# A change to a kernel

A Trainium2 kernel in raw Bass. Each change is traced through the code before it is run; then its result is given, and at the end why.

## The inputs

From the reference program:

~~~python
kernel_name = 'mk_decoder_preln_d1_seqx_r8_d22f24'
~~~

The reference program's inputs, by name, type and shape:

~~~text
x: float32 [16, 128, 256]
ctx_1024: float32 [16, 128, 128]
fside_BxSx2_0: float32 [16, 128, 2]
L0_attn_q_w: float32 [256, 256]
L0_attn_q_b: float32 [256]
L0_attn_k_w: float32 [16, 256]
L0_attn_k_b: float32 [16]
L0_attn_v_w: float32 [16, 256]
L0_attn_v_b: float32 [16]
L0_attn_o_w: float32 [256, 256]
L0_attn_o_b: float32 [256]
L0_xattn_Wq: float32 [256, 256]
L0_xattn_Wkv: float32 [128, 512]
L0_xattn_Wout: float32 [256, 256]
L0_xattn_bout: float32 [256]
L0_ffn_router_w: float32 [16, 256]
L0_ffn_w_gate: float32 [16, 256, 176]
L0_ffn_w_up: float32 [16, 256, 176]
L0_ffn_w_down: float32 [16, 176, 256]
L0_ffn_sh_gate: float32 [256, 704]
L0_ffn_sh_up: float32 [256, 704]
L0_ffn_sh_down: float32 [704, 256]
L0_ffn_sh_gate_w: float32 [256, 1]
~~~

## The kernel

This version passes the check below. Parts that the changes do not touch are left out, as marked.

~~~python
from contextlib import ExitStack
import concourse.bass as bass
from concourse import mybir
F32 = mybir.dt.float32
F32R = mybir.dt.float32r
BF16 = mybir.dt.bfloat16
ALU = mybir.AluOpType
ACT = mybir.ActivationFunctionType
AX = mybir.AxisListType
P = 128
NB = 16
D = 256
KC = D // P
# ... lines 14 to 22 left out
VW = 32
# ... lines 24 to 27 left out
TOK = NB * P
TT = 512
NT = TOK // TT
CA, CB = 5, 6
CG = CA + CB
UG = CG * NT
NG = 2
NU = NG * UG + CB * NT
RAW = CB * P
# ... lines 37 to 42 left out
def need(eng, sem, value):
    if isinstance(value, int) and value <= 0:
        return
    eng.wait_ge(sem, value)
def valid(j, c, n):
    return not isinstance(j, int) or 0 <= 4 * j + c < n
def cap(value, most):
    return min(value, most) if isinstance(value, int) else value
def steps(eng, step, first, enter, looped, last):
    for c in range(first, enter):
        step(0, c)
    with eng.Fori(0, looped) as j:
# ... lines 55 to 58 left out
def prepare(nc, io, g, tmp):
    def sb(name, shape, dt=F32):
        return tmp.enter_context(nc.sbuf_tensor(name, shape, dt))
    def sem(name):
        return tmp.enter_context(nc.semaphore(name))
    qo_nat = sb("qo_nat", [P, 2, KC, D])
    kvr_nat = sb("kvr_nat", [NE + 1, 3, D])
    bias_row = sb("bias_row", [1, D + 96])
    qb_dh = sb("qb_dh", [1, D])
    one = sb("one", [1, 1])
    wq_nat = sb("wq_nat", [P, KC, D])
# ... lines 70 to 73 left out
    x, s1, mid, acc = g["x"], g["s1"], g["mid"], g["acc"]
    ident, nident, identb = g["ident"], g["nident"], g["identb"]
# ... lines 76 to 80 left out
    with nc.Block() as block:
        @block.sync
        def _(sp):
# ... lines 84 to 91 left out
            sp.dma_start(g["ob"][:, 0, :], io["o_b"].rearrange("(a n) -> a n", a=1).partition_broadcast(P)).then_inc(ob_in, 16)
            sp.dma_start(g["ob"][:, 1, :], io["bout"].rearrange("(a n) -> a n", a=1).partition_broadcast(P)).then_inc(ob_in, 16)
            sp.wait_ge(ob_in, 32)
        @block.scalar
        def _(act):
            act.wait_ge(rows_zero, 1)
            act.dma_start(bias_row[:, 0:D], io["q_b"].rearrange("(a n) -> a n", a=1)).then_inc(row_in, 16)
            for r in range(3):
                act.dma_start(bias_row[:, D + 32 * r:D + 32 * r + HD_A], io["k_b"].rearrange("(a n) -> a n", a=1)).then_inc(row_in, 16)
# ... lines 101 to 110 left out
        def _(pool):
            nc.gpsimd.memset(bias_row[:], 0.0).then_inc(rows_zero, 1)
            nc.gpsimd.memset(ident[:], 0.0).then_inc(cleared, 1)
# ... lines 114 to 117 left out
            for t, v in ((ident, 1.0), (nident, -1.0)):
# ... lines 119 to 125 left out
            nc.gpsimd.tensor_copy(identb[:], ident[:]).then_inc(built, 1)
# ... lines 127 to 132 left out
        def _(dve):
# ... lines 134 to 138 left out
            parts = ident[:].rearrange("p (g w) -> p g w", g=4)
            nc.vector.tensor_copy(gather, parts[:, :, 0:HD_B + 1])
            nc.vector.tensor_reduce(g["of_head"][:], ident[:].rearrange("p (r i) -> p i r", i=4), AX.X, ALU.add)
            dve.wait_ge(row_in, 80)
            nc.vector.tensor_copy(qb_dh[:].rearrange("p (d h) -> p h d", h=UH), bias_row[:, 0:D].rearrange("p (h d) -> p h d", d=HD_A)).then_inc(turned_row, 1)
# ... lines 144 to 149 left out
            nc.vector.tensor_scalar(af[:, 1, :], af[:, 0, :], 3.141592653589793 / 2, None, ALU.add).then_inc(turned, 1)
            dve.wait_ge(turned, 3)
            nc.vector.tensor_scalar(turns[:], af, 1 / (2 * 3.141592653589793), ROUND, ALU.mult, ALU.add).then_inc(turned, 1)
# ... lines 153 to 155 left out
            a1, t1 = (v.rearrange("p s b f -> p (s b f)") if v is not turns else v for v in (ang[:], turns))
            tf = turns[:].rearrange("p s n -> p (s n)")
            nc.vector.scalar_tensor_tensor(a1, tf, -TWO_PI_HI, a1, ALU.mult, ALU.add).then_inc(turned, 1)
            dve.wait_ge(turned, 6)
            nc.vector.scalar_tensor_tensor(a1, tf, -TWO_PI_LO, a1, ALU.mult, ALU.add).then_inc(consts, 1)
# ... lines 161 to 170 left out
            for k in range(KC):
                for r in range(2):
                    nc.vector.tensor_copy(g["wqT"][:, k, :].rearrange("p (d h) -> p h d", h=UH)[:, 8 * r:8 * r + 8, :],
                                          s1[:, 0, P * (2 * k + r):P * (2 * k + r) + P].rearrange("p (h d) -> p h d", d=HD_A)).then_inc(wT_out, 1)
            dve.wait_ge(wT_done, 2)
            nc.vector.tensor_copy(g["woT"][:].rearrange("p k n -> p (k n)"), s1[:, 1, :]).then_inc(wT_out, 1)
# ... lines 177 to 186 left out
        def _(pe):
            pe.wait_ge(built, 2)
            pe.wait_ge(w_in, 96)
            for i in range(2):
                for k in range(KC):
                    for r in range(2):
                        last = nc.tensor.transpose(s1[:, i, P * (2 * k + r):P * (2 * k + r) + P], qo_nat[:, i, r, P * k:P * k + P], ident[:])
                last.then_inc(wT_done, 1)
            for w in range(3):
                for k in range(KC):
                    n = NE + 1 if w == 2 else UH
                    last = nc.tensor.transpose(mid[:, 64 * w + 32 * k:64 * w + 32 * k + n], kvr_nat[0:n, w, P * k:P * k + P], ident[0:n, 0:n])
# ... lines 199 to 204 left out
            nc.tensor.matmul(acc[0:96, 2:3], bias_row[:, D:D + 96], one[:], start=True, stop=True).then_inc(wT_done, 1)
def self_attention(nc, g, tmp):
    def sb(name, shape, dt=F32):
        return tmp.enter_context(nc.sbuf_tensor(name, shape, dt))
    def sem(name):
        return tmp.enter_context(nc.semaphore(name))
    x, s1, s2, mid, acc = g["x"], g["s1"], g["s2"], g["mid"], g["acc"]
# ... lines 212 to 217 left out
    xn = sb("xn", [P, 2, D])
# ... lines 219 to 229 left out
    o = sb("o", [P, 2, D])
# ... lines 231 to 233 left out
    (init, ln_stats, ln_aggr, eps_done, rstd_done, xn_done, trx_done, xnT_done, proj_done, qkv_out, q_hi, q_split,
     k_hi, ks_done, ob_added, s1_done, max_done, mx_hi, mx_split, mT_done, mT_out, s2_done, exp_done, pv_done, sums_out, tb_done, rc_done,
     o_normed, trO_done, oT_done, out_done, x_added) = (sem("a_" + n) for n in (
        "init", "ln_stats", "ln_aggr", "eps_done", "rstd_done", "xn_done", "trx_done", "xnT_done", "proj_done", "qkv_out",
        "q_hi", "q_split", "k_hi", "ks_done", "ob_added", "s1_done", "max_done", "mx_hi", "mx_split", "mT_done", "mT_out",
        "s2_done", "exp_done", "pv_done", "sums_out", "tb_done", "rc_done", "o_normed", "trO_done", "oT_done", "out_done", "x_added"))
    AHEAD = 4
# ... lines 241 to 243 left out
    def tables(c):
        return (2 * (c + AHEAD), 2 * (c + AHEAD) + 1) if -AHEAD <= c < 0 else ()
    def at(j, c):
        return 4 * j + c, c % SLOTS, j + c // SLOTS
    with nc.Block() as block:
        @block.sync
        def _(sp):
            def step(j, c):
                if valid(j, c + 3, NB):
# ... lines 253 to 255 left out
                    for row, part in ((0, qhi), (32, qhi), (64, qlo)):
                        for k in range(KC):
                            sp.dma_start(qs[row + 8 * k:row + 8 * k + 8, s].bitcast(F32),
# ... lines 259 to 265 left out
        def _(pool):
            nc.gpsimd.memset(v[:], 1.0).then_inc(init, 1)
            def step(j, c):
                if valid(j, c + 3, NB):
# ... lines 270 to 272 left out
                    if not (isinstance(b, int) and b < 2):
                        _, s_2, r_2 = at(j, c + 1)
                        pool.wait_ge(stack_in[s_2], 16 * STACK_DMAS * (r_2 + 1))
                    nc.gpsimd.tensor_tensor(qhi[:, p].rearrange("p k t -> p (k t)"), qf[:, p].rearrange("p k t -> p (k t)"), g["zero"][:, 0:1].broadcast_to([P, D]), ALU.add).then_inc(q_hi, 1)
# ... lines 277 to 279 left out
                    if isinstance(b, int) and b == 0:
                        pool.wait_ge(init, 2)
                    nc.gpsimd.tensor_tensor(ks[0:96, s], kf[:, p], g["zero"][0:96, 0:1].broadcast_to([96, P]), ALU.add).then_inc(k_hi, 1)
                if valid(j, c + AHEAD, NB):
                    b, s, r = at(j, c + AHEAD)
                    pool.wait_ge(xn_done, b + 1)
                    nc.gpsimd.tensor_tensor(x[:, b, :], x[:, b, :], g["ob"][:, 0, :], ALU.add).then_inc(ob_added, 1)
                if valid(j, c + LN_AHEAD, NB):
                    b, s, r = at(j, c + LN_AHEAD)
                    pool.wait_ge(ln_aggr, b + 1)
                    nc.gpsimd.tensor_tensor(rstd[:, s, 0:1], mv[:, s, 1:2], g["ln_eps"][:, 0:1], ALU.add).then_inc(eps_done, 1)
# ... lines 291 to 294 left out
        def _(dve):
            nc.vector.memset(ks[:].bitcast(F32), 1.0).then_inc(init, 1)
            def step(j, c):
                moments, ahead, split, p1, done = (valid(j, c + d, NB) for d in (LN_AHEAD, AHEAD, 3, 2, -1))
                bm, sm, _ = at(j, c + LN_AHEAD)
                b, s, r = at(j, c + AHEAD)
                b1, sl1, _ = at(j, c + 2)
                b0, sl0, _ = at(j, c - 1)
                done = done and not (isinstance(b0, int) and b0 < 0)
                def row_max(n):
                    if p1:
# ... lines 306 to 308 left out
                        nc.vector.tensor_reduce(mx[:, 4 * n:4 * n + 4], s1[:, n % 2, :].rearrange("p (h k) -> p h k", h=4),
# ... lines 310 to 322 left out
                if moments:
                    if isinstance(bm, int) and bm in (0, 4):
# ... lines 325 to 344 left out
                if done:
                    dve.wait_ge(out_done, b0 + 1)
                    dve.wait_ge(ob_added, b0 + 1)
                    nc.vector.tensor_tensor(x[:, b0, :], mid[:, 0:D], x[:, b0, :], ALU.add).then_inc(x_added, 1)
# ... lines 349 to 357 left out
        def _(act):
            def step(j, c):
                def exps(u):
                    if valid(j, c, NB):
                        b, s, _ = at(j, c)
                        act.wait_ge(s2_done, 2 * b + u + 1)
                        need(act, pv_done, 2 * b + u - 1)
                        nc.scalar.activation(pt[:, u].rearrange("p h q -> p (h q)"), s2[:, u].rearrange("p a n -> p (a n)"),
                                             ACT.Exp, scale=HD_A ** -0.5).then_inc(exp_done, 1)
                if valid(j, c - 1, NB):
                    b, s, _ = at(j, c - 1)
                    act.wait_ge(pv_done, 2 * b + 2)
# ... lines 370 to 372 left out
                if valid(j, c - 1, NB):
                    b, s, _ = at(j, c - 1)
                    act.wait_ge(trO_done, b + 1)
                    nc.scalar.copy(oT[:, s % 2].rearrange("p k t -> p (k t)"), mid[:, 0:D]).then_inc(oT_done, 1)
                if valid(j, c + 1, NB):
                    b, s, _ = at(j, c + 1)
                    act.wait_ge(mT_done, b + 1)
                    if not (isinstance(b, int) and b < 2):
# ... lines 381 to 384 left out
                if valid(j, c + AHEAD, NB):
                    b, s, _ = at(j, c + AHEAD)
                    p = s % 2
                    act.wait_ge(trx_done, b + 1)
                    nc.scalar.copy(xnT[:, p].rearrange("p k t -> p (k t)"), mid[:, 0:D]).then_inc(xnT_done, 1)
                    act.wait_ge(proj_done, b + 1)
                    need(act, q_split, b - 1)
                    need(act, ks_done, b - 1)
                    if isinstance(b, int) and b == 0:
                        act.wait_ge(init, 2)
                    for k in range(KC):
                        nc.scalar.activation(qf[:, p, k, :], mid[:, P * k:P * k + P], ACT.Identity, bias=g["qkb"][:, k:k + 1])
                    nc.scalar.activation(kf[:, p, :], mid[0:96, 256:384], ACT.Identity, bias=g["qkb"][0:96, 2:3])
                    nc.scalar.copy(v[:, s, 0:HD_A], mid[:, 384:400]).then_inc(qkv_out, 1)
                for n in tables(c):
                    act.wait_ge(tab_done, n + 1)
                    nc.scalar.copy(rope[:, n // 4, 4 * (n % 4):4 * (n % 4) + 4, :].rearrange("p b t -> p (b t)"),
                                   s2[:, n % 2, 0, :]).then_inc(tab_out, 1)
            steps(act, step, -LN_AHEAD, 1, 2, NB)
        @block.tensor
        def _(pe):
            def step(j, c):
                b1, sl1, r1 = at(j, c + 2)
                b2, sl2, r2 = at(j, c)
                b0, sl0, _ = at(j, c - 1)
                b3, sl3, _ = at(j, c + AHEAD)
                ahead, p1, pm, p2, done = (valid(j, c + d, NB) for d in (AHEAD, 2, 1, 0, -1))
                def scores(n):
# ... lines 413 to 418 left out
                    nc.tensor.matmul(s1[:, n % 2, :], g["identb"][:], g["mask_q"][:], start=True, stop=False)
                    for h in range(4):
                        last = nc.tensor.matmul(s1[:, n % 2, P * h:P * h + P], qs[0:MROW, sl1, 4 * n + h, :], ks[0:MROW, sl1, :],
                                                start=False, stop=(h == 3))
                    last.then_inc(s1_done, 1)
                def shifted(u):
                    if not p2:
                        return
                    if u == 0:
                        pe.wait_ge(mrow_in[sl2], 16 * (r2 + 1))
                        if isinstance(b2, int) and b2 == 0:
                            pe.wait_ge(tab_out, 8)
                    need(pe, exp_done, 2 * b2 + u - 1)
                    for q in range(2):
                        nc.tensor.matmul(s2[:, u, q, :], g["identb"][:], g["mask_k"][:], start=True, stop=False)
                        last = nc.tensor.matmul(s2[:, u, q, :], ks[:, sl2, :], qs[:, sl2, 8 * u + 4 * q:8 * u + 4 * q + 4, :],
                                                start=False, stop=True)
                    last.then_inc(s2_done, 1)
                def values(u):
                    if not p2:
                        return
                    pe.wait_ge(exp_done, 2 * b2 + u + 1)
                    if u == 0:
                        need(pe, o_normed, b2)
                        pe.wait_ge(mT_out, cap(b2 + 2, NB))
                    for q in range(2):
                        row = VW * (2 * u + q)
                        last = nc.tensor.matmul(acc[row:row + VW, :], v[:, sl2, :], pt[:, u, 4 * q:4 * q + 4, :], start=True, stop=True)
                    last.then_inc(pv_done, 1)
                def turn_x():
                    if ahead:
                        pe.wait_ge(xn_done, b3 + 1)
                        need(pe, qkv_out, b3)
                        need(pe, x_added, b3 - AHEAD)
                        for k in range(KC):
                            last = nc.tensor.transpose(mid[:, P * k:P * k + P], xn[:, sl3 % 2, P * k:P * k + P], g["ident"][:])
                        last.then_inc(trx_done, 1)
                    for n in tables(c):
                        pe.wait_ge(widened, 2 * n + 2)
                        need(pe, tab_out, n - 1)
                        for q in range(4):
                            last = nc.tensor.transpose(s2[:, n % 2, 0, P * q:P * q + P], wide[:, n % 2, q, :], g["ident"][:])
# ... lines 461 to 478 left out
                if done:
                    pe.wait_ge(sums_out, b0 + 1)
                    for i in range(4):
                        last = nc.tensor.transpose(acc[:, P * i:P * i + P], sums[:, P * i:P * i + P], g["ident"][:])
# ... lines 483 to 485 left out
                if done:
                    pe.wait_ge(o_normed, b0 + 1)
                    pe.wait_ge(qkv_out, cap(b0 + AHEAD + 1, NB))
                    for k in range(KC):
                        last = nc.tensor.transpose(mid[:, P * k:P * k + P], o[:, sl0 % 2, P * k:P * k + P], g["ident"][:])
                    last.then_inc(trO_done, 1)
                if pm:
                    pe.wait_ge(mx_split, b2 + 2)
                    need(pe, o_normed, b2)
                    if isinstance(b2, int) and b2 <= 0:
                        need(pe, mT_out, b2 + 1)
                    nc.tensor.matmul(acc[0:32, 384:512], mxs[:, (sl2 + 1) % 2].rearrange("p a h -> p (a h)"), g["nident"][:],
                                     start=True, stop=True).then_inc(mT_done, 1)
                shifted(1)
                if done:
                    pe.wait_ge(oT_done, b0 + 1)
                    for k in range(KC):
                        last = nc.tensor.matmul(mid[:, 0:D], oT[:, sl0 % 2, k, :], g["woT"][:, k, :], start=(k == 0), stop=(k == KC - 1))
                    last.then_inc(out_done, 1)
                values(0)
# ... lines 506 to 514 stand in the diff
        return tmp.enter_context(nc.sbuf_tensor(name, shape, dt))
    def sem(name):
        return tmp.enter_context(nc.semaphore(name))
    x, s1, s2, mid, acc = g["x"], g["s1"], g["s2"], g["mid"], g["acc"]
    NUNIT = 2 * NB
    QK = 4 * P
    kst, of_head = g["kst"], g["of_head"]
    qst = sb("b_qst", [MROW, SLOTS, 4, P], F32R)
    q_spread = sb("b_q_spread", [MROW + 2, 2, UH, P], F32R)
# ... lines 524 to 528 left out
    xn = sb("b_xn", [P, 2, D])
# ... lines 530 to 542 left out
    o = sb("b_o", [P, 2, D])
# ... lines 544 to 548 left out
    (init, ln_stats, ln_aggr, eps_done, rstd_done, xn_done, trx_done, xcT_done, qk_done, qk_swapped, qk_out, sin_done,
     turned, qk_hi, qk_lo, ob_added, v_done, v_out, s1_done, max_done, mx_hi, mx_split, mT_done, mT_out, s2_done, exp_done,
     q_spread_a, q_spread_p, k_spread_p, k_spread_v, sums_out, tb_done, pv_done, rc_done, o_normed, trO_done, oT_done, out_done, x_added) = (sem("b_s_" + n) for n in (
        "init", "ln_stats", "ln_aggr", "eps_done", "rstd_done", "xn_done", "trx_done", "xcT_done", "qk_done", "qk_swapped",
        "qk_out", "sin_done", "turned", "qk_hi", "qk_lo", "ob_added", "v_done", "v_out", "s1_done", "max_done", "mx_hi",
        "mx_split", "mT_done", "mT_out", "s2_done", "exp_done", "q_spread_a", "q_spread_p", "k_spread_p", "k_spread_v", "sums_out", "tb_done", "pv_done", "rc_done", "o_normed", "trO_done", "oT_done",
# ... lines 555 to 564 left out
    def k_spread_half(eng, ops, j, c, u, done):
# ... lines 566 to 568 left out
        eng.wait_ge(k_in[s], 16 * TERMS * (r + 1))
        need(eng, s1_done, 4 * b - 4)
# ... lines 571 to 573 left out
    with nc.Block() as block:
# ... lines 575 to 604 left out
        def _(pool):
            nc.gpsimd.memset(v[:], 1.0).then_inc(init, 1)
            def step(j, c):
# ... lines 608 to 626 left out
                if c % 2 and has(j, c + LN_AHEAD):
                    b, p = batch(j, c + LN_AHEAD)
                    pool.wait_ge(ln_aggr, b + 1)
                    nc.gpsimd.tensor_tensor(rstd[:, p, 0:1], mv[:, p, 1:2], g["ln_eps"][:, 0:1], ALU.add).then_inc(eps_done, 1)
# ... lines 631 to 633 left out
                    nc.gpsimd.tensor_tensor(x[:, b, :], x[:, b, :], g["ob"][:, 1, :], ALU.add).then_inc(ob_added, 1)
            steps(pool, step, FIRST, ENTER, LOOPED, LAST)
        @block.vector
        def _(dve):
            def step(j, c):
# ... lines 639 to 641 left out
                def row_max(n):
                    if p1:
# ... lines 644 to 646 left out
                        nc.vector.tensor_reduce(mx[:, 4 * n:4 * n + 4], s1[:, n % 2, :].rearrange("p (h k) -> p h k", h=4),
# ... lines 648 to 661 left out
                if not even and has(j, c + TURN_AHEAD):
# ... lines 663 to 665 left out
                    nc.vector.tensor_tensor(by_cos[:], by_cos[:], by_sin[:], ALU.add).then_inc(turned, 1)
# ... lines 667 to 676 left out
                if not even and has(j, c - 3) and has(j, c - 2):
# ... lines 678 to 680 left out
                    nc.vector.tensor_tensor(x[:, b0, :], mid[:, 0:D], x[:, b0, :], ALU.add).then_inc(x_added, 1)
# ... lines 682 to 701 left out
        def _(act):
            def step(j, c):
                even = c % 2 == 0
                def exps(u):
                    if has(j, c):
                        b, s, _ = at(j, c)
                        act.wait_ge(s2_done, 2 * b + u + 1)
                        need(act, pv_done, 2 * b + u - 1)
                        nc.scalar.activation(pt[:, u].rearrange("p h q -> p (h q)"), s2[:, u].rearrange("p a n -> p (a n)"),
# ... lines 711 to 722 left out
                if has(j, c - 1):
                    b, s, _ = at(j, c - 1)
                    act.wait_ge(pv_done, 2 * b + 2)
                    need(act, tb_done, b)
                    nc.scalar.copy(sums[:], acc[:]).then_inc(sums_out, 1)
                if even and has(j, c + V_AHEAD):
                    b, p = batch(j, c + V_AHEAD)
                    act.wait_ge(v_done, b + 1)
                    if isinstance(b, int) and b == 0:
                        act.wait_ge(init, 1)
                    nc.scalar.copy(v[:, p, :, 0:HD_B], mid[:, 0:D].rearrange("p (h d) -> p h d", h=NH_B)).then_inc(v_out, 1)
# ... lines 734 to 736 left out
                if not even and has(j, c - 3) and has(j, c - 2):
                    b, p = batch(j, c - 3)
                    act.wait_ge(trO_done, b + 1)
                    nc.scalar.copy(oT[:, p].rearrange("p k t -> p (k t)"), mid[:, 0:D]).then_inc(oT_done, 1)
                if not even and has(j, c + TURN_AHEAD):
                    b, p = batch(j, c + TURN_AHEAD)
                    act.wait_ge(turned, b + 1)
                    if not (isinstance(b, int) and b < 2):
# ... lines 745 to 753 left out
                if has(j, c + 1):
                    b, s, _ = at(j, c + 1)
                    act.wait_ge(mT_done, b + 1)
                    if not (isinstance(b, int) and b < 2):
# ... lines 758 to 770 left out
        def _(pe):
            def step(j, c):
# ... lines 773 to 778 left out
                def scores(n):
# ... lines 780 to 787 left out
                    nc.tensor.matmul(s1[:, n % 2, :], qst[:, sl1, n, :], k_spread[:, sl1 % 2, 4 * n:4 * n + 4, :],
                                     start=True, stop=True).then_inc(s1_done, 1)
                def shifted(u):
# ... lines 791 to 798 left out
                    for q in range(2):
                        last = nc.tensor.matmul(s2[:, u, q, :], kst[:, sl2, 2 * u + q, :], q_spread[:, sl2 % 2, 8 * u + 4 * q:8 * u + 4 * q + 4, :],
                                                start=True, stop=True)
                    last.then_inc(s2_done, 1)
                def values(u, d):
                    if not has(j, c + d):
                        return
                    b, _, _ = at(j, c + d)
                    half = (c + d) % 2
                    bt, par = batch(j, c + d - half)
                    pe.wait_ge(exp_done, 2 * b + u + 1)
                    if u == 0:
                        need(pe, o_normed, b)
                        pe.wait_ge(mT_out, cap(b + 2, NUNIT))
                        if half == 0:
                            pe.wait_ge(v_out, bt + 1)
                    for h in range(8):
                        row, col = VW * (2 * u + h // 4), P * (h % 4)
                        head = UH * half + 4 * (h % 4) + 2 * u + h // 4
                        last = nc.tensor.matmul(acc[row:row + VW, col:col + P], v[:, par, head, :], pt[:, u, h, :],
                                                start=True, stop=True)
                    last.then_inc(pv_done, 1)
                scores(0)
                values(1, -1)
                if not odd and has(j, c + V_AHEAD):
# ... lines 824 to 826 left out
                    nc.tensor.matmul(mid[:, 0:D], xcT[:, p, KC, :], g["wkv"][:, D:2 * D], start=True, stop=True).then_inc(v_done, 1)
# ... lines 828 to 835 left out
                if not odd and has(j, c + PROJ_AHEAD):
# ... lines 837 to 841 left out
                    for k in range(KC):
                        nc.tensor.transpose(mid[:, P * k:P * k + P], xn[:, p, P * k:P * k + P], g["ident"][:])
                    nc.tensor.transpose(mid[:, 2 * P:3 * P], ctx[:, p, :], g["ident"][:]).then_inc(trx_done, 1)
                scores(2)
                if odd and has(j, c - 3) and has(j, c - 2):
# ... lines 847 to 850 left out
                    for k in range(KC):
                        last = nc.tensor.transpose(mid[:, P * k:P * k + P], o[:, p, P * k:P * k + P], g["ident"][:])
                    last.then_inc(trO_done, 1)
                shifted(1)
                if has(j, c + 1):
                    pe.wait_ge(mx_split, b2 + 2)
                    need(pe, o_normed, b2)
                    if isinstance(b2, int) and b2 <= 0:
# ... lines 859 to 862 left out
                if odd and has(j, c - 3) and has(j, c - 2):
                    b, p = batch(j, c - 3)
                    pe.wait_ge(oT_done, b + 1)
                    for k in range(KC):
                        last = nc.tensor.matmul(mid[:, 0:D], oT[:, p, k, :], g["wout"][:, k, :], start=(k == 0), stop=(k == KC - 1))
# ... lines 868 to 877 left out
                values(0, 0)
            steps(pe, step, FIRST, ENTER, LOOPED, LAST)
def unit(j, c):
    if c >= UG:
        j, c = j + 1, c - UG
    if isinstance(j, int) and j == NG:
        t, q = divmod(c, CB)
        rows = LASTC if q == CB - 1 else P
        return NG, c, t, q, CG * NG + q, rows, q == 0, q == CB - 1
    if c < CA * NT:
        t, q = divmod(c, CA)
        return j, c, t, q, CG * j + q, P, q == 0, q == CA - 1
    t, q = divmod(c - CA * NT, CB)
    return j, c, t, CB + q, CG * j + CA + q, P, q == 0, q == CB - 1
def mixture(nc, io, g, out, tmp):
    def sb(name, shape, dt=F32):
        return tmp.enter_context(nc.sbuf_tensor(name, shape, dt))
    def sem(name):
        return tmp.enter_context(nc.semaphore(name))
    x, ident, s1, s2, last2 = g["x"], g["ident"], g["s1"], g["s2"], g["last2"]
    NSLOT = 2 * CB
# ... lines 899 to 901 left out
    ROWS = NE + NSH
    stored_weights = nc.dram_tensor("token_weights", [ROWS, TOK], F32, kind="Internal").ap()
    combT = sb("combT", [ROWS, 2, TT])
    per_row = sb("per_row", [P, 4, TT])
    wgu = sb("wgu", [P, NSLOT, 2, KC, 2, P], F32R)
    wd = sb("wd", [P, NSLOT, 2, D], F32R)
    raw_gu = sb("raw_gu", [P, 2, KC, RAW])
    raw_d = sb("raw_d", [P, CB, D])
    logits_ps, yT = last2[:, 1, :], last2
    raw_in, w_hi, w_lo = sem("raw_in"), sem("w_hi"), sem("w_lo")
    weights_stored = [sem(f"weights_stored{i}") for i in range(2)]
    wide_in = [sem(f"wide_in{i}") for i in range(4)]
# ... lines 914 to 916 left out
    (gate_done, up_done, silu_done, prod_done, h_done, h_hi, h_lo, down_done, y_added) = (sem("u_" + n) for n in (
        "gate_done", "up_done", "silu_done", "prod_done", "h_done", "h_hi", "h_lo", "down_done", "y_added"))
    yt_done, x_final, stored = sem("yt_done"), sem("x_final"), sem("stored")
    comb_ready, raw_tail = sem("comb_ready"), sem("raw_tail")
    GROUP_DMAS = 9
    FREE = 4
    BT = TT // P
    NR = NB // BT
# ... lines 925 to 933 left out
    sg = sb("silu_gate", [P, 2, TT])
    prod = sb("prod", [P, TT])
    h = sb("h_full", [P, 2, TT])
    xn = h[:].rearrange("p a (i d) -> p (a i) d", d=D)
    xf = sg
    lgT = prod
    hhi = sb("h_hi", [P, 4, TT], F32R)
    hlo = sb("h_lo", [P, 4, TT], F32R)
    def mix_steps(eng, step, last):
        for c in range(2):
            step(0, c)
        with eng.Fori(0, NG) as j:
            for c in range(2, UG + 2):
                step(j, c)
        for c in range(NG * UG + 2, last + 1):
            step(c // UG, c % UG) if c < (NG + 1) * UG else step(NG, c - NG * UG)
    def exists(j, c):
        return not isinstance(j, int) or 0 <= UG * j + c < NU
    def back(j, c, n):
        c -= n
        return (j, c) if c >= 0 else (j - 1, c + UG)
    def pieces(j, c):
        slot, rows = unit(j, c)[3], unit(j, c)[5]
        start = P * (slot if slot < CB else CA + slot - CB)
        found, row = [], 0
        while row < rows:
            e = (start + row) // FE
            end = min(rows, FE * (e + 1) - start)
            found.append((row, end, e))
            row = end
        return found
    def wide_loads(j, c):
        if c >= UG:
            j, c = j + 1, c - UG
# ... lines 968 to 973 stand in the diff
        if 3 <= c <= 18 and c % 3 == 0:
            return CB + c // 3 - 1, c // 3 - 1, P
        if c >= 24 and c % 4 == 0 and c // 4 - 6 < CA:
            return c // 4 - 6, c // 4 - 6, P
        return None
    def split_count(j, c):
        if isinstance(j, int) and j == NG:
            return CG * NG + CB - 1
        return CG * j + (CA + c // 3 - 1 if c <= 18 else CG + c // 4 - 6)
    def raw_wait(eng, j, c):
        if isinstance(j, int) and j == NG:
            eng.wait_ge(raw_tail, 16)
        else:
            eng.wait_ge(raw_in, 16 * GROUP_DMAS * (2 * j + (2 if c <= 18 else 3)))
    with nc.Block() as block:
        @block.sync
        def _(sp):
            down = io["w_down"].rearrange("e i n -> (e i) n")
            def columns(e, n, lo, first, width):
                for w, name in enumerate(("w_gate", "w_up")):
                    for k in range(KC):
                        sp.dma_start(raw_gu[:, w, k, lo:lo + n * width].rearrange("p (e i) -> p e i", e=n),
                                     io[name][e:e + n, P * k:P * k + P, first:first + width].rearrange("e p i -> p e i")).then_inc(raw_in, 16)
            def store_weights():
                for n in range(NT):
                    sp.wait_ge(comb_out, n + 1)
                    sp.dma_start(stored_weights[:, TT * n:TT * n + TT], combT[:, n % 2, :]).then_inc(weights_stored[n % 2], 16)
            for j in range(NG):
                need(sp, w_lo, CG * j)
                cut = CA * P - 3 * FE
                columns(8 * j, 3, 0, 0, FE)
                columns(8 * j + 3, 1, 3 * FE, 0, cut)
                row = CG * P * j
# ... lines 1007 to 1012 stand in the diff
                row += CA * P
                sp.dma_start(raw_d[:, 0:CB, :], down[row:row + CB * P, :].rearrange("(c p) n -> p c n", p=P)).then_inc(raw_in, 16)
            sp.wait_ge(w_lo, CG * NG)
            for w, name in enumerate(("sh_gate", "sh_up")):
                for k in range(KC):
                    for half in range(2):
                        cols = slice(2 * FE * half, 2 * FE * (half + 1))
                        sp.dma_start(raw_gu[:, w, k, cols], io[name][P * k:P * k + P, cols]).then_inc(raw_in, 16)
# ... lines 1021 to 1027 stand in the diff
        def _(pool):
            def split_lo(slot, raw, rows, n):
                pool.wait_ge(w_hi, n + 1)
                nc.gpsimd.tensor_tensor(wgu[:, slot, :, :, 1, 0:rows].rearrange("p w k n -> p (w k) n"),
                                        raw_gu[:, :, :, P * raw:P * raw + rows].rearrange("p w k n -> p (w k) n"),
                                        wgu[:, slot, :, :, 0, 0:rows].rearrange("p w k n -> p (w k) n").bitcast(F32), ALU.subtract)
                nc.gpsimd.tensor_tensor(wd[0:rows, slot, 1, :], raw_d[0:rows, raw, :],
                                        wd[0:rows, slot, 0, :].bitcast(F32), ALU.subtract).then_inc(w_lo, 1)
            for n in range(NR):
                four = slice(BT * n, BT * n + BT)
                pool.wait_ge(ln_aggr, BT * n + BT)
# ... lines 1039 to 1047 stand in the diff
                if exists(j, c):
                    rows = unit(j, c)[5]
                    pool.wait_ge(h_hi, u + 1)
                    pool.wait_ge(down_done, u - 3 + FREE)
                    nc.gpsimd.tensor_tensor(hlo[0:rows, c % 4, :], h[0:rows, c % 2, :], hhi[0:rows, c % 4, :].bitcast(F32),
                                            ALU.subtract).then_inc(h_lo, 1)
                at = split_at(j, c)
                if at:
                    split_lo(*at, split_count(j, c))
            mix_steps(pool, step, NU - 1)
        @block.scalar
        def _(act):
            def split_hi(slot, raw, rows, n):
                nc.scalar.copy(wgu[:, slot, :, :, 0, 0:rows].rearrange("p w k n -> p (w k) n"),
                               raw_gu[:, :, :, P * raw:P * raw + rows].rearrange("p w k n -> p (w k) n"))
                nc.scalar.copy(wd[0:rows, slot, 0, :], raw_d[0:rows, raw, :]).then_inc(w_hi, 1)
            def logits_out(n):
                act.wait_ge(lgT_done, n + 1)
                need(act, logit_done, n)
                nc.scalar.copy(lgT[0:NE + 1, :], s2[0:NE + 1, 0, 0, :]).then_inc(lgT_out, 1)
            for n in range(NR):
                if n:
                    act.wait_ge(lgT_done, n)
                    act.wait_ge(x_lo, n)
                for a in range(2):
                    act.wait_ge(trx_done, 2 * n + a + 1)
# ... lines 1074 to 1082 stand in the diff
                                 ACT.Exp, scale=-1.0).then_inc(r_exp, 1)
            for q in range(1, CA):
                split_hi(q, q, P, q)
            for n in range(4):
# ... lines 1087 to 1103 stand in the diff
                    rows = unit(j, c)[5]
                    act.wait_ge(gate_done, u + 1)
                    need(act, prod_done, u - 1)
                    nc.scalar.activation(sg[0:rows, c % 2, :], s1[0:rows, c % 2, :], ACT.Silu).then_inc(silu_done, 1)
                jb, cb = back(j, c, 1)
                if exists(jb, cb):
                    rows = unit(jb, cb)[5]
# ... lines 1111 to 1117 stand in the diff
                    act.wait_ge(down_done, FREE + UG * j + (0 if c <= 18 else CA * NT))
                    split_hi(*at, None)
            mix_steps(act, step, NU)
        @block.vector
        def _(dve):
            nc.vector.memset(pr[:, :, NE:NE + 4], -1.0).then_inc(r_dve, 1)
            def moments(n):
                for b in range(BT * n, BT * n + BT):
                    nc.vector.bn_stats(stats[:, b, :], x[:, b, :]).then_inc(ln_stats, 1)
                dve.wait_ge(ln_stats, BT * n + BT)
                for b in range(BT * n, BT * n + BT):
                    nc.vector.bn_aggr(mv[:, b, :], stats[:, b, :]).then_inc(ln_aggr, 1)
            def normalised(n):
                dve.wait_ge(rstd_done, n + 1)
                need(dve, trx_done, 2 * n)
                for i in range(BT):
                    b = BT * n + i
                    last = nc.vector.tensor_scalar(xn[:, i, :], x[:, b, :], mv[:, b, 0:1], rstd[:, 1, b:b + 1], ALU.subtract, ALU.mult)
                last.then_inc(xn_done, 1)
            def lo_parts(n):
                dve.wait_ge(x_hi, 2 * n + 2)
                nc.vector.tensor_tensor(xlo[:, :, TT * n:TT * n + TT], xf[:], xhi[:, :, TT * n:TT * n + TT].bitcast(F32),
# ... lines 1140 to 1160 left out
            then(nc.vector.tensor_reduce(red[:, 1, :], pr[:, :, 0:NE], AX.X, ALU.add))
# ... lines 1162 to 1168 left out
                last = nc.vector.match_replace(out=rest[:, b, :], in_to_replace=top[:, b, :], in_values=pr[:, b, :], imm_value=0.0)
            then(last)
            then(nc.vector.tensor_tensor(comb[:, :, 0:NE], pr[:, :, 0:NE], rest[:, :, 0:NE], ALU.subtract))
            then(nc.vector.tensor_reduce(red[:, 2, :], comb[:, :, 0:NE], AX.X, ALU.add))
            then(nc.vector.tensor_scalar(red[:, 2, :], red[:, 2, :], 1e-9, None, ALU.max))
            then(nc.vector.reciprocal(red[:, 2, :], red[:, 2, :]))
            then(nc.vector.tensor_tensor(comb[:, :, 0:NE], comb[:, :, 0:NE], wide(red[:, 2, :]), ALU.mult))
            dve.wait_ge(r_exp, 2)
# ... lines 1177 to 1182 stand in the diff
                    rows = unit(j, c)[5]
                    need(dve, h_done, u)
                    dve.wait_ge(silu_done, u + 1)
                    dve.wait_ge(up_done, u + 1)
                    nc.vector.tensor_tensor(prod[0:rows, :], s2[0:rows, c % 2, 0, :], sg[0:rows, c % 2, :], ALU.mult).then_inc(prod_done, 1)
                    dve.wait_ge(prod_done, u + 1)
                    need(dve, h_lo, u - 1)
                    dve.wait_ge(wide_in[c % 4], 16 * wide_loads(j, c))
                    nc.vector.tensor_tensor(h[0:rows, c % 2, :], per_row[0:rows, c % 4, :], prod[0:rows, :], ALU.mult).then_inc(h_done, 1)
                jb, cb = back(j, c, 2)
                if exists(jb, cb) and unit(jb, cb)[7]:
# ... lines 1194 to 1203 stand in the diff
            return 2 * NT * j + (c // CA if c < CA * NT else NT + (c - CA * NT) // CB)
        @block.tensor
        def _(pe):
            def transposes(n):
                pe.wait_ge(xn_done, n + 1)
                need(pe, x_hi, 2 * n)
                for a in range(2):
                    for i in range(2):
                        for k in range(KC):
                            last = nc.tensor.transpose(s1[:, a, D * i + P * k:D * i + P * k + P], xn[:, 2 * a + i, P * k:P * k + P], ident[:])
                    last.then_inc(trx_done, 1)
            transposes(0)
            for n in range(NR):
                pe.wait_ge(x_full, 2 * n + 2)
                for k in range(KC):
                    last = nc.tensor.matmul(s2[0:NE + 1, 0, 0, :], g["wr"][:, k, :], xf[:, k, :], start=(k == 0), stop=(k == KC - 1))
# ... lines 1220 to 1223 left out
                for i in range(BT):
                    col = (NE + 1) * (BT * n + i)
                    last = nc.tensor.transpose(logits_ps[:, col:col + NE + 1], lgT[0:NE + 1, P * i:P * i + P], ident[0:NE + 1, 0:NE + 1])
                last.then_inc(logit_done, 1)
            def comb_transposes():
                pe.wait_ge(comb_ready, 1)
                for n in range(4):
                    need(pe, comb_out, n - 1)
                    for q in range(4):
                        last = nc.tensor.transpose(s2[0:ROWS, n % 2, 1, P * q:P * q + P], comb[:, 4 * n + q, :], ident[:])
                    last.then_inc(comb_trans, 1)
            pe.wait_ge(x_lo, NR)
            pe.wait_ge(x_hi, NB // 2)
            def three(ps, w_hi_ap, w_lo_ap, m_hi, m_lo, start, stop):
# ... lines 1238 to 1243 stand in the diff
                    gj, gc, t, slot, chunk, rows, first, last_of = unit(j, c)
                    pe.wait_ge(w_lo, chunk + 1)
                    toks = slice(TT * t, TT * t + TT)
                    need(pe, silu_done, u - 1)
                    for w, ps, done in ((0, s1[0:rows, c % 2, :], gate_done), (1, s2[0:rows, c % 2, 0, :], up_done)):
                        if w == 1:
                            need(pe, prod_done, u - 1)
                        for k in range(KC):
# ... lines 1252 to 1254 left out
                    if isinstance(u, int) and u == 0:
                        comb_transposes()
                jb, cb = back(j, c, 2)
                if exists(jb, cb):
                    gj, gc, t, slot, chunk, rows, first, last_of = unit(jb, cb)
                    if first:
                        pe.wait_ge(y_added, tiles(gj, gc) + 1)
                    pe.wait_ge(h_lo, u - 1)
                    r = cb % 4
                    for m in range(2):
# ... lines 1265 to 1278 stand in the diff
            return ctx.enter_context(nc.sbuf_tensor(name, shape, dt))
        g = {
            "x": sb("x_sb", [P, NB, D]),
            "ident": sb("ident", [P, P]), "nident": sb("nident", [P, P]), "identb": sb("identb", [P, P], BF16),
            "ln_eps": sb("ln_eps", [P, 4]), "ln_pow": sb("ln_pow", [P, 4]), "ones_row": sb("ones_row", [1, P]), "zero": sb("zero", [P, 4]),
            "wr": sb("wr", [P, KC, NE + 1]),
            "s1": ctx.enter_context(nc.psum_tensor("s1", [P, 2, 512], F32)),
            "s2": ctx.enter_context(nc.psum_tensor("s2", [P, 2, 2, 512], F32)),
            "x_in": [ctx.enter_context(nc.semaphore(n)) for n in ("first_x_in", "rest_x_in")],
        }
        last2 = ctx.enter_context(nc.psum_tensor("last2", [P, 2, 512], F32))
        g["last2"], g["mid"], g["acc"] = last2, last2[:, 0, :], last2[:, 1, :]
        with ExitStack() as att:
            def sa(name, shape, dt=F32):
                return att.enter_context(nc.sbuf_tensor(name, shape, dt))
            g.update({
                "ob": sa("ob", [P, 2, D]), "vb_row": sa("vb_row", [1, HD_A]),
                "wqT": sa("wqT", [P, KC, D]), "woT": sa("woT", [P, KC, D]), "wkT": sa("wkT", [P, KC, 96]),
                "wvT": sa("wvT", [P, KC, HD_A]), "qkb": sa("qkb", [P, 3]),
                "wqB": sa("wqB", [P, KC, 2, P]), "wkB": sa("wkB", [P, 2, P]), "wkv": sa("wkv", [P, 2 * D]),
                "wout": sa("wout", [P, KC, D]), "rope": sa("rope", [P, 2, NB, P]),
# ... lines 1300 to 1334 left out
~~~

## The check

Each version is built for the chip and then run in the instruction-level simulator with its race detector on. The run must end, and the outputs must be finite and agree with the reference within bounds. A version can fail by a data race, a semaphore race, a deadlock, NaN or inf, wrong values, a read of memory that it has not written, or a refusal by the build. The simulator fills memory that was never written with NaN and refuses most reads of bytes that still belong to an earlier tile.

## Change 1, to the kernel above

~~~diff
--- before.py
+++ after.py
@@ -506,9 +506,9 @@
                 if c != -2:
                     turn_x()
                 scores(3)
-                values(1)
                 if c != -2:
                     project()
+                values(1)
             steps(pe, step, -LN_AHEAD, 1, 2, NB)
 def cross_attention(nc, io, g, tmp):
     def sb(name, shape, dt=F32):
@@ -968,6 +968,18 @@
         def loads(g, last):
             return sum(len(pieces(g, i)) for i in range(c % 4, last + 1, 4))
         return loads(0, UG - 1) * j + loads(j if isinstance(j, int) else 0, c)
+    def spread_weights(eng, j, c):
+        if exists(j, c):
+            t = unit(j, c)[2]
+            for first, last, e in pieces(j, c):
+                row = e + 8 * (j + 1 if c >= UG else j)
+                eng.dma_start(per_row[first:last, c % 4, :],
+                              stored_weights[bass.ds(row, 1), TT * t:TT * t + TT].partition_broadcast(last - first)).then_inc(wide_in[c % 4], 16)
+    def final_tile(j, c):
+        if not (isinstance(j, int) and j == NG):
+            return None
+        t, over = divmod(c - (CB + 3), CB)
+        return t if over == 0 and 0 <= t < NT - 1 else None
     def split_at(j, c):
         if isinstance(j, int) and j == NG:
             return (CB - 1, CB - 1, LASTC) if c == 2 else None
@@ -1007,6 +1019,10 @@
                 sp.dma_start(raw_d[:, 0:CA, :], down[row:row + CA * P, :].rearrange("(c p) n -> p c n", p=P)).then_inc(raw_in, 16)
                 if j == 0:
                     store_weights()
+                    for i in range(2):
+                        sp.wait_ge(weights_stored[i], 32)
+                    for c in range(4):
+                        spread_weights(sp, 0, c)
                 sp.wait_ge(w_lo, CG * j + CA)
                 columns(8 * j + 3, 1, 0, cut, FE - cut)
                 columns(8 * j + 4, 4, FE - cut, 0, FE)
@@ -1021,7 +1037,7 @@
             sp.dma_start(raw_d[:, 0:CA, :], io["sh_down"][0:CA * P, :].rearrange("(c p) n -> p c n", p=P)).then_inc(raw_in, 16)
             sp.dma_start(raw_d[0:LASTC, CA, :], io["sh_down"][CA * P:NSH * FE, :]).then_inc(raw_tail, 16)
             for n in range(4):
-                sp.wait_ge(x_final, 4 * n + 4)
+                sp.wait_ge(x_final, 2 * n + 2)
                 sp.dma_start(out[4 * n:4 * n + 4].rearrange("b p d -> p b d"), x[:, 4 * n:4 * n + 4, :]).then_inc(stored, 16)
             sp.wait_ge(stored, 64)
         @block.gpsimd
@@ -1039,9 +1055,10 @@
                 nc.gpsimd.tensor_tensor(rstd[:, 0, four], mv[:, four, 1], g["ln_eps"][:, 0:1].broadcast_to([P, BT]), ALU.add).then_inc(eps_done, 1)
                 pool.wait_ge(eps_done, n + 1)
                 nc.gpsimd.tensor_tensor(rstd[:, 1, four], rstd[:, 0, four], g["ln_pow"][:, 0:1].broadcast_to([P, BT]), ALU.pow).then_inc(rstd_done, 1)
+            split_lo(0, 0, P, 0)
             nc.gpsimd.memset(y[:, 0], 0.0).then_inc(down_done, FREE)
             nc.gpsimd.memset(y[:, 1], 0.0).then_inc(y_added, 1)
-            for q in range(CA):
+            for q in range(1, CA):
                 split_lo(q, q, P, q)
             def step(j, c):
                 u = UG * j + c
@@ -1074,9 +1091,10 @@
                     src = s1[:, a, :].rearrange("p (i k t) -> p i k t", i=2, k=KC)
                     nc.scalar.copy(xf[:, :, 2 * P * a:2 * P * a + 2 * P].rearrange("p k (i t) -> p i k t", i=2), src).then_inc(x_full, 1)
                     nc.scalar.copy(xhi[:, :, TT * n + 2 * P * a:TT * n + 2 * P * a + 2 * P].rearrange("p k (i t) -> p i k t", i=2), src).then_inc(x_hi, 1)
+                if n == 1:
+                    act.wait_ge(raw_in, 16 * GROUP_DMAS)
+                    split_hi(0, 0, P, 0)
                 logits_out(n)
-            act.wait_ge(raw_in, 16 * GROUP_DMAS)
-            split_hi(0, 0, P, 0)
             act.wait_ge(r_dve, 2)
             nc.scalar.activation(pr[:, :, 0:NE], lg[:], ACT.Exp).then_inc(r_exp, 1)
             nc.scalar.activation(comb[:, :, NE], logits_ps[:, 0:NB * (NE + 1)].rearrange("p (b e) -> p b e", b=NB)[:, :, NE],
@@ -1087,17 +1105,6 @@
                 act.wait_ge(comb_trans, n + 1)
                 need(act, weights_stored[n % 2], 16 * (n // 2))
                 nc.scalar.copy(combT[:, n % 2, :], s2[0:ROWS, n % 2, 1, :]).then_inc(comb_out, 1)
-            def spread_weights(j, c):
-                if exists(j, c):
-                    t = unit(j, c)[2]
-                    for first, last, e in pieces(j, c):
-                        row = e + 8 * (j + 1 if c >= UG else j)
-                        act.dma_start(per_row[first:last, c % 4, :],
-                                      stored_weights[bass.ds(row, 1), TT * t:TT * t + TT].partition_broadcast(last - first)).then_inc(wide_in[c % 4], 16)
-            act.wait_ge(weights_stored[0], 32)
-            act.wait_ge(weights_stored[1], 32)
-            for c in range(3):
-                spread_weights(0, c)
             def step(j, c):
                 u = UG * j + c
                 if exists(j, c):
@@ -1111,7 +1118,8 @@
                     act.wait_ge(h_done, u)
                     act.wait_ge(down_done, u - 4 + FREE)
                     nc.scalar.copy(hhi[0:rows, cb % 4, :], h[0:rows, cb % 2, :]).then_inc(h_hi, 1)
-                spread_weights(j, c + 3)
+                if not isinstance(j, int) or UG * j + c > 0:
+                    spread_weights(act, j, c + 3)
                 at = split_at(j, c)
                 if at:
                     raw_wait(act, j, c)
@@ -1177,6 +1185,12 @@
             then(nc.vector.tensor_scalar(red[:, 3, :], comb[:, :, NE], 1.0, None, ALU.add))
             then(nc.vector.reciprocal(red[:, 3, :], red[:, 3, :]))
             nc.vector.tensor_copy(comb[:, :, NE:NE + NSH], red[:, 3, :].unsqueeze(2).broadcast_to([P, NB, NSH])).then_inc(comb_ready, 1)
+            def final_add(t):
+                for a in range(2):
+                    b = BT * t + 2 * a
+                    dve.wait_ge(yt_done, 2 * t + a + 1)
+                    nc.vector.tensor_tensor(x[:, b:b + 2, :].rearrange("p b d -> p (b d)"), s2[:, a, 1, :],
+                                            x[:, b:b + 2, :].rearrange("p b d -> p (b d)"), ALU.add).then_inc(x_final, 1)
             def step(j, c):
                 u = UG * j + c
                 if exists(j, c):
@@ -1194,10 +1208,10 @@
                     gj, gc, t = unit(jb, cb)[0:3]
                     dve.wait_ge(down_done, UG * jb + cb + 1 + FREE)
                     nc.vector.tensor_tensor(y[:, :, TT * t:TT * t + TT], last2[:], y[:, :, TT * t:TT * t + TT], ALU.add).then_inc(y_added, 1)
+                if final_tile(j, c) is not None:
+                    final_add(final_tile(j, c))
             mix_steps(dve, step, NU + 1)
-            for b in range(NB):
-                dve.wait_ge(yt_done, b + 1)
-                nc.vector.tensor_tensor(x[:, b, :], s1[:, b % 2, 0:D], x[:, b, :], ALU.add).then_inc(x_final, 1)
+            final_add(NT - 1)
         def tiles(j, c):
             if isinstance(j, int) and j == NG:
                 return 2 * NT * NG + c // CB
@@ -1238,6 +1252,14 @@
                 nc.tensor.matmul(ps, w_hi_ap, m_hi, start=start, stop=False)
                 nc.tensor.matmul(ps, w_hi_ap, m_lo, start=False, stop=False)
                 return nc.tensor.matmul(ps, w_lo_ap, m_hi, start=False, stop=stop)
+            def final_transposes(t):
+                pe.wait_ge(y_added, 2 * NT * NG + t + 2)
+                need(pe, x_final, 2 * t)
+                for a in range(2):
+                    for i in range(2):
+                        for m in range(2):
+                            last = nc.tensor.transpose(s2[:, a, 1, D * i + P * m:D * i + P * m + P], y[:, m, P * (BT * t + 2 * a + i):P * (BT * t + 2 * a + i) + P], ident[:])
+                    last.then_inc(yt_done, 1)
             def step(j, c):
                 u = UG * j + c
                 if exists(j, c):
@@ -1265,14 +1287,10 @@
                         last = three(last2[:, m, :], wd[0:rows, slot, 0, P * m:P * m + P], wd[0:rows, slot, 1, P * m:P * m + P],
                                      hhi[0:rows, r, :], hlo[0:rows, r, :], first, last_of)
                     last.then_inc(down_done, 1)
+                if final_tile(j, c) is not None:
+                    final_transposes(final_tile(j, c))
             mix_steps(pe, step, NU + 1)
-            pe.wait_ge(silu_done, NU)
-            for b in range(NB):
-                pe.wait_ge(y_added, (2 * NG + 1) * NT + 1)
-                need(pe, x_final, b - 1)
-                for m in range(2):
-                    last = nc.tensor.transpose(s1[:, b % 2, P * m:P * m + P], y[:, m, P * b:P * b + P], ident[:])
-                last.then_inc(yt_done, 1)
+            final_transposes(NT - 1)
 def build(nc, io, out):
     with ExitStack() as ctx:
         def sb(name, shape, dt=F32):
~~~

### Trace

1. Hunks in order.
 - Self-attention PE: `values(1)` (bank acc, `exp_done`, `pv_done`) moves after `project()`.
 - `spread_weights(eng, j, c)` becomes shared; `final_tile` is new.
 - SP: waits `weights_stored[i] >= 32`, then spreads c = 0..3 into `per_row`, raising `wide_in`.
 - SP output waits become `x_final >= 2n+2`.
 - Pool: `split_lo(0)` moves before the y memsets.
 - ACT: `split_hi(0)` moves into router trip n == 1; its `weights_stored` waits and first spreads go, and step 0 skips its spread.
 - DVE: `final_add(t)` reads `s2[:, a, 1, :]` and writes x, at steps given by `final_tile` and once at the end.
 - PE: `final_transposes(t)` writes `s2[:, a, 1, :]`, replacing the tail through s1 and its `silu_done` wait.

2. Constants: NT = 4, CA = 5, CB = 6, CG = 11, UG = 44, NG = 2, NU = 88 + 24 = 112, BT = 512/128 = 4. CG*P = 1408 rows over eight experts gives FE = 176.

3. Can `values(1)` after `project()` make a cycle? The body of `project` is left out; its consumer on ACT is printed. ACT copies xnT after `trx_done`, then waits `proj_done`. In the same step ACT's printed `pv_done` needs are 2b+2 for unit c-1 (the previous step's `values(1)`), 2b-1 for `exps(0)` and 2b for `exps(1)`. The last is met by `values` of the previous batch. None needs this step's `values(1)`, so ACT reaches xnT and PE reaches `project`. After that, `exp_done >= 2b+2` needs `s2_done` from `shifted(1)`, issued earlier. No cycle appears in the printed lines.

4. Does the swap disturb PSUM? `values(1)` writes acc and the ACT consumer shows the projection in mid, which are separate banks of `last2`. Next step's mT matmul into acc[0:32, 384:512] still follows, and ACT's copy of acc still waits `pv_done` 2b+2. The Trainium skill's PSUM page says that a start flag clears bits only in its own bank, so the order between mid and acc does not matter.

5. SP spreads, first trips. `store_weights` stores n = 0..3, two per semaphore, so 32 on each is the full count. Only then do the reads of `stored_weights` begin, which the skill's DMA page requires, since a queue alone does not order a read after a write. `spread_weights(sp, 0, c)` uses integer j, row = e, and the same pieces that `wide_loads` counts.

6. Could SP stall there? `comb_out` 4 needs PE's `comb_transposes` in step 0, which needs `w_lo >= 1`. That needs `raw_in` 144: two `columns` calls of four DMAs plus one raw_d load make nine, all issued before `store_weights`. The next SP wait, `w_lo` 5, needs splits 0..4 and no later SP load. The chain is acyclic.

7. ACT lost its `weights_stored` waits; what orders its first reads? Step (0,0) skips. Step (0,1) spreads c = 4 after `act.wait_ge(h_done, u)` with u = 1. Unit 0's h product waited on `wide_in[0]`, raised by SP's DMA, issued after SP's two waits. The chain store, SP, wide_in[0], DVE, h_done, ACT is complete.

8. Can `wide_in[0]` be met by mixed increments? Unit 4's load is issued only after unit 0's wait has passed. Unit 7 comes in step 4 after `h_done` 4, so unit 3 has consumed SP's c = 3 load. In the loop j is not an integer, so every step spreads c+3; in the tail UG*2+c > 0. No unit is loaded twice: 0..3 come from SP and 4 onward from ACT. The slot overwrite, (c+3)%4 = (c-1)%4, follows `h_done` of unit c-1.

9. `split_hi(0)` at n == 1: NR = 4, so it runs once and `w_hi` still goes to 1 before splits 1..4. Its `raw_in` wait is 144, and later `raw_in` increments sit behind `w_lo` 5, so that value is not ambiguous. It writes slot 0 of wgu and wd, which are own allocations, unlike the views xn, xf and lgT.

10. Pool waits `w_hi` 1 before adding FREE to `down_done`. Does ACT up to n == 1 need either? Its printed needs there are trx_done, lgT_done, x_lo and raw_in; Pool's rstd work for all n precedes `split_lo(0)`. The memsets still run before CA's other splits, and later waiters on y_added and down_done merely start later.

11. `final_tile` with j = 2: c - 9 divisible by 6 gives c = 9, 15, 21 for t = 0, 1, 2. The tail runs c = 2 to 25, so t = 3 (c = 27) is never met inside it; the explicit calls handle it. The register-j loop returns None.

12. `y_added` counts: memset 1, groups 2*8 = 16, then tile t makes 18+t. The wait is 16+t+2 = 18+t, exactly tile t finished; for t = 3 it is 21, the removed wait's value. DVE adds tile 0 in its step 7 (back 2 gives cb = 5, the last chunk), which needs only PE work through step 7. PE's step 9 can therefore proceed. DVE's `final_add(0)` in its step 9 waits `yt_done` 1 and 2, raised by PE step 9 after unit 9's gate and up work. No circular wait.

13. Bank use: s1 takes two banks, s2 four, last2 two. `s2[:, a, 1, :]` is its own bank; up results use `s2[:, c%2, 0, :]`. Its earlier use is `comb_transposes`, read by ACT before all its steps; PE has since waited on `silu_done`, which ACT raised later. Reuse at t = 1 waits `x_final` 2, at t = 3 waits 6: both adds of the previous tile are finished. While DVE reads a = 0, PE writes a = 1, a different bank. s1 is not touched, so dropping `silu_done >= NU` exposes nothing.

14. Values: a = 1, i = 0, t = 2 takes tokens of block 10; DVE adds to x[:, 10:12, :], 512 columns in order i, m. That matches the width of one bank. DVE takes one PSUM input, which the skill's PSUM page allows. Transposes read only tile t's columns of y while DVE updates later tiles' columns.

15. `x_final` rises twice per tile, to 8; SP waits 2, 4, 6, 8 and each covers blocks 4n..4n+3. `yt_done` waits run 1 to 8 and are all supplied.

16. Weighing: the riskiest access is ACT's read of `stored_weights` without its own wait, closed by `act.wait_ge(h_done, u)` in step (0,1). Next is the early final transposes into s2, closed by the `y_added` count and `need(pe, x_final, 2 * t)`. The unseen body of `project` leaves a small doubt. The forecast is that the check is passed.

Verdict before the run: it passes the check (chance of passing: 90 in 100).

### Result

The version failed with a data race.

~~~text
RaceCondition: Single-core race (core 0)
WRITE(v) without proper synchronization with prior op READ(v) which is PE instruction #178, but this WRITE is only synchronized with PE instructions through #176.
Prior Instruction I-1638 :  PE Matmult out=[dt.float32@last2_set+98816:[[1024, 32], [1, 512]]] in=[dt.float32@pt_set+1536:[[2048, 128], [1, 512]], dt.float32@v_set:[[128, 128], [1, 32]]] start_tensor_calc=True stop_tensor_calc=True tile_size=(128, 32) tile_position=(0, 96)  update:S[a_pv_done]++1
Current Instruction I-1137 : ACT TensorCopy out=[dt.float32@v_set:[[128, 128], [1, 16]]] in=[dt.float32@last2_set+384:[[1024, 128], [1, 16]]]  update:S[a_qkv_out]++1
~~~

## Trying a fix

The race is on `v`: ACT's copy I-1137 writes columns 0:16 of slot 0 while PE's I-1638 (#178), at tile position (0, 96), may still read that slot. That matmul is `values(1)`, q = 1; it raises `a_pv_done`. The row of 128 floats with reads 32 wide gives `v` four slots, so batch b+4 reuses batch b's. ACT copies `v` after `proj_done`, which the old order raised after `values(1)`. Moving `values(1)` after `project()` leaves #177 and #178 uncovered; ACT is synchronised only through #176, likely the projection's end. A repair must order the copy after `pv_done` 2(b-4)+2. A wait directly before the `v` copy keeps the early projection; restoring PE order would not. `pt` and `acc` have their own `pv_done` waits.

~~~diff
--- before.py
+++ after.py
@@ -396,4 +396,5 @@
                         nc.scalar.activation(qf[:, p, k, :], mid[:, P * k:P * k + P], ACT.Identity, bias=g["qkb"][:, k:k + 1])
                     nc.scalar.activation(kf[:, p, :], mid[0:96, 256:384], ACT.Identity, bias=g["qkb"][0:96, 2:3])
+                    need(act, pv_done, 2 * (b - AHEAD) + 2)
                     nc.scalar.copy(v[:, s, 0:HD_A], mid[:, 384:400]).then_inc(qkv_out, 1)
                 for n in tables(c):
~~~

The count covers both `values` of the slot's last user; for batches 0 to 3 it is at most 0 and `need` skips it. A cycle is the new risk: `values(1)` needs `exp_done` 2(b-4)+2, and every left-out ACT line that can call `exps(1)` stands earlier in the step, so PE can finish after `project()`. The mixture's waits and counts also close, though this race stopped the run before they were proven. A pass is likely. Chance of passing: 88 in 100.

The patched version passed the check.

The run confirms that the race is gone and no second fault shows; the patched version was not run on a chip. The wait cures the fault. It gives up overlapping the `v` copy, and so `qkv_out`, with `values(1)`; the `qf` and `kf` copies keep theirs. `values(1)` before `project()` would also mend it, undoing that hunk. That `project` raises `proj_done` is inferred, because its body is left out. No run tested the mixture hunks alone.

## Why change 1 failed

A slot of a ring may be rewritten only after its last reader has finished. Before the change, PE's program order gave ACT that knowledge through `act.wait_ge(proj_done, b + 1)`; without it, ACT's printed waits on `pv_done` reach only 2c in step c.

A chip is exposed too: the Trainium skill's architecture page says engines run in parallel unless a semaphore orders them, and calls unsynced access to one memory a real hazard.

The trace in hindsight. Steps 3 and 4 are where it fell short: what step 3 says of a cycle holds, and step 4's finding that the order does not matter is true of PSUM alone. Step 3 asked only about a cycle. Step 4 asked "does the swap disturb PSUM?" and closed on mid and acc being separate banks. The SBUF operands of the moved matmul, `v[:, sl2, :]` and `pt`, were never checked for a later writer. It was assumed that moving a reader later can harm only the banks it writes.

The material was at hand. Step 3 had even listed ACT's `pv_done` waits: 2b+2 for unit c-1 is 2c, and `exps(1)` also asks 2c, so none reaches the 2c+2 that `values(1)` raises. The finding that nothing on ACT needs this step's `values(1)` was read as good news about deadlock; it also meant that nothing held ACT back. The patched version adds that need, and its run ended without a deadlock.

The step 16 ranking followed from this: it named `stored_weights` as the riskiest access and left only doubt about the body of `project`. On the later hunks, the deciding steps 7 and 12 hold.

To carry over. When an instruction moves behind another that raises a semaphore, list the writers of every buffer it reads, SBUF operands included, and the readers and writers of every buffer it writes, and check whether any of them relied on that semaphore to know that its access was over. With a ring of slots, compare the prefetch distance with the slot count.
